# A change to a kernel

A Trainium2 kernel in raw Bass for eight cores. Each change is traced through the code before it is run; then its result is given, and at the end why.

## The inputs

From the reference program:

~~~python
kernel_name = 'mk_sandwich_d1_jaxref_1024_7beb0c'
def setup_inputs(seed: int = 0):
    np.random.seed(seed)
    _w = jnp.asarray
    def _L0_attn_setup():
        import jax, jax.numpy as jnp
        import numpy as np
        NUM_HEADS = 16
        HEAD_DIM = 64
        DIM = NUM_HEADS * HEAD_DIM
        SCALE = HEAD_DIM ** (-0.25)
        key = jax.random.key(seed)
        ks = jax.random.split(key, 6)
        B, L = (2, 2048)
        s = DIM ** (-0.5)
        return {'x': jax.random.normal(ks[0], (B, L, DIM), dtype=jnp.float32), 'Wq': jax.random.normal(ks[1], (DIM, DIM), dtype=jnp.float32) * s, 'Wk': jax.random.normal(ks[2], (DIM, DIM), dtype=jnp.float32) * s, 'Wv': jax.random.normal(ks[3], (DIM, DIM), dtype=jnp.float32) * s, 'Wo': jax.random.normal(ks[4], (DIM, DIM), dtype=jnp.float32) * s, 'bo': jnp.zeros((DIM,), dtype=jnp.float32)}
    _L0_attn_in = _L0_attn_setup()
    def _L0_ffn_setup():
        import jax, jax.numpy as jnp
        import numpy as np
        D_IN, D_HID = (1024, 4096)
        def _ternary(key, shape):
            return jax.random.randint(key, shape, -1, 2).astype(jnp.float32)
        def _tlin(x, w, s):
            return jnp.einsum('bsi,oi->bso', x, w) * s
        key = jax.random.key(seed)
        ks = jax.random.split(key, 12)
        inv = lambda fan: 1.0 / np.sqrt(fan).astype(np.float32)
        return {'x': jax.random.normal(ks[0], (4, 2048, D_IN), dtype=jnp.float32), 'w1_w': _ternary(ks[1], (D_HID, D_IN)), 'w1_s': jax.random.uniform(ks[2], (D_HID,), dtype=jnp.float32) * inv(D_IN), 'w2_w': _ternary(ks[3], (D_HID, D_IN)), 'w2_s': jax.random.uniform(ks[4], (D_HID,), dtype=jnp.float32) * inv(D_IN), 'h1_w': _ternary(ks[5], (D_HID, D_HID)), 'h1_s': jax.random.uniform(ks[6], (D_HID,), dtype=jnp.float32) * inv(D_HID), 'h2_w': _ternary(ks[7], (D_HID, D_HID)), 'h2_s': jax.random.uniform(ks[8], (D_HID,), dtype=jnp.float32) * inv(D_HID), 'w3_w': _ternary(ks[9], (D_IN, D_HID)), 'w3_s': jax.random.uniform(ks[10], (D_IN,), dtype=jnp.float32) * inv(D_HID)}
    _L0_ffn_in = _L0_ffn_setup()
    _d = {
        "L0_attn_x": _L0_attn_in["x"],
        "L0_attn_Wq": _L0_attn_in["Wq"],
        "L0_attn_Wk": _L0_attn_in["Wk"],
        "L0_attn_Wv": _L0_attn_in["Wv"],
        "L0_attn_Wo": _L0_attn_in["Wo"],
        "L0_attn_bo": _L0_attn_in["bo"],
        "L0_ffn_w1_w": _L0_ffn_in["w1_w"],
        "L0_ffn_w1_s": _L0_ffn_in["w1_s"],
        "L0_ffn_w2_w": _L0_ffn_in["w2_w"],
        "L0_ffn_w2_s": _L0_ffn_in["w2_s"],
        "L0_ffn_h1_w": _L0_ffn_in["h1_w"],
        "L0_ffn_h1_s": _L0_ffn_in["h1_s"],
        "L0_ffn_h2_w": _L0_ffn_in["h2_w"],
        "L0_ffn_h2_s": _L0_ffn_in["h2_s"],
        "L0_ffn_w3_w": _L0_ffn_in["w3_w"],
        "L0_ffn_w3_s": _L0_ffn_in["w3_s"],
    }
    _x0 = _d["L0_attn_x"]
    _d["L0_attn_x"] = jax.random.normal(jax.random.fold_in(jax.random.key(seed), 1), (8, 4096, 1024), dtype=_x0.dtype)
    del _x0
    return _d
~~~

## The kernel

This version passes the check below. Parts that the changes do not touch are left out, as marked.

~~~python
import contextlib
import numpy as np
import concourse.bass as bass
import concourse.mybir as mybir
from concourse.bass_utils import run_bass_kernel_spmd
F32 = mybir.dt.float32
BF16 = mybir.dt.bfloat16
I32 = mybir.dt.int32
AF = mybir.ActivationFunctionType
ALU = mybir.AluOpType
EPS = 1e-5
T, D, HID, NHP = 4096, 1024, 4096, 8
DC = D // 128
HC = HID // 128
NU = T // 128
NB = T // 512
NP = NB * NHP
BPP = 16
NK = NP * BPP
NSLOT = 5
def make_order():
    base = []
    def group(key, n):
        base.append(("mm", key, n))
    def point(*what):
        base.append(("at",) + what)
    for u in range(4):
        base.append(("T", u))
    for g in range(NB):
        todo = [("K", 0, g)] + [("V", 0, 4 * g + i) for i in range(4)]
        if g == 0:
            todo.append(("Q", 0, 0))
        for i, key in enumerate(todo):
            group(key, DC)
            if g + 1 < NB and i < 4:
                base.append(("T", 4 * (g + 1) + i))
    late = [("Q", hp, g) for g in (2, 3, 4, 5) for hp in range(NHP)]
    early = [("Q", hp, g) for g in (1, 6, 7) for hp in range(NHP)]
    for key in [("K", 1, g) for g in range(6)]:
        group(key, DC)
    for hp in range(NHP):
        point("pair", hp)
        todo = []
        if hp < NHP - 1:
            todo += [("K", hp + 1, g) for g in range(0 if hp else 6, NB)] + [("Q", hp + 1, 0)]
        if hp < 3:
            todo += [("V", 1, c) for c in range(11 * hp, min(11 * hp + 11, NU))]
        else:
            n = 2 if hp < NHP - 1 else 16
            todo += early[2 * (hp - 3):2 * (hp - 3) + n]
        for key in todo:
            group(key, DC)
    for key in late[:8]:
        group(key, DC)
    late = late[8:]
    for b in range(NB + 1):
        def between(i):
            if b:
                group(("W", b - 1, i // 4, i % 4), HC)
            else:
                for key in late[3 * i:3 * i + 3]:
                    group(key, DC)
        if b < NB:
            point("z", b)
            for oh in range(2):
                for t in range(4):
                    group(("Z", b, oh, t), NHP)
            point("zst", b, 0)
            for i in range(8):
                between(i)
                if i in (2, 3, 4, 5):
                    group(("X", b, i - 2), 1)
                if i < 3:
                    point("zst", b, i + 1)
                if i < 4:
                    point("res", b, i)
                if 1 <= i < 5:
                    point("ln2", b, i - 1)
        else:
            for i in range(8):
                between(i)
            break
        if b:
            point("ln3", b - 1)
        for s in range(HC // 4 + 1):
            if s < HC // 4:
                for i in range(4):
                    group(("U", b, 4 * s + i), DC)
            if s:
                for i in range(4):
                    group(("G", b, 4 * s - 4 + i), DC)
                if b and s <= 4:
                    point("fin", b - 1, s - 1)
        for s in range(2):
            for oc in range(HC):
                group(("H", b, s, oc), HC)
    point("ln3", NB - 1)
    for t in range(4):
        point("fin", NB - 1, t)
    z_at, h_at, pair_at, p = {}, {}, [], 0
    for it in base:
        if it[0] == "mm":
            if it[1][0] == "H" and it[1][2:] == (0, 0):
                h_at[it[1][1]] = p
            p += it[2]
        elif it[:2] == ("at", "z"):
            z_at[it[2]] = p
        elif it[:2] == ("at", "pair"):
            pair_at.append(p)
    fall = []
    lead = 12
    for b in range(NB):
        gap = 16 if b else 10
        end = z_at[b] - lead * gap - 16
        if b == 0:
            to = [pair_at[0]] + [p + 3 * DC for p in pair_at[1:]] + [end]
            for hp in range(NHP):
                fall += [to[hp] + i * (to[hp + 1] - to[hp]) // BPP for i in range(BPP)]
        else:
            n = NHP * BPP - lead
            fall += [h_at[b - 1] + i * (end - h_at[b - 1]) // n for i in range(n)]
        fall += [end + i * gap for i in range(lead)]
    order, p, k = [], 0, 0
    due, after = [], []
    def bursts():
        nonlocal k
        while k < len(fall) and fall[k] <= p:
            order.append(("B", k))
            for a in after:
                order.append(("at", "scale", a))
            after.clear()
            if k >= BPP and k % BPP == 3:
                due.append(k // BPP - 1)
            k += 1
    for it in base:
# ... lines 136 to 143 left out
        for j in range(it[2]):
            n = len(order)
            if k < len(fall) and fall[k] <= p:
                if j > lo:
                    order.append(("mm", it[1], lo, j))
# ... lines 149 to 151 left out
        order.append(("mm", it[1], lo, it[2]))
    assert k == len(fall) and not due and not after
    return order
GROUP_LEN = {"K": DC, "Q": DC, "V": DC, "Z": NHP, "X": 1, "N": 1, "U": DC, "G": DC,
             "H": HC, "W": HC}
def build_program():
    ORDER = make_order()
    FX, EVN, kq, KQ = {}, {}, 0, {}
    n_act = n_dve = 0
    for it in ORDER:
        if it[0] == "mm" and it[3] == GROUP_LEN[it[1][0]]:
            key = it[1]
            FX[key] = len(FX)
            if key[0] in "KQVN":
                n_act += 1
                EVN[key] = n_act
                if key[0] in "KQ":
                    KQ[key] = kq
                    kq += 1
            else:
                n_dve += 1
                EVN[key] = n_dve
    BY_FX = {i: key for key, i in FX.items()}
    WB = {}
    for what in ([("wo", i) for i in range(2)]
                 + [(w, s) for s in range(HC // 4) for w in ("w1", "w2")]
                 + [(w, oc) for w in ("h1", "h2") for oc in range(HC)]
                 + [("w3", i) for i in range(8)]):
        WB[what] = len(WB)
    USES = {}
    SLABS = []
    def slab_of(key, j):
        kind = key[0]
        if kind == "Z":
            return key[1], "wo", key[2]
        if kind == "U":
            return key[1], "w1", key[2] // 4
        if kind == "G":
            return key[1], "w2", key[2] // 4
        if kind == "H":
            return key[1], ("h1", "h2")[key[2]], key[3]
        return key[1], "w3", key[2] * 4 + j // 8
    for it in ORDER:
        if it[0] == "mm" and it[1][0] in "ZUGHW":
            for j in range(it[2], it[3]):
                use = slab_of(it[1], j)
                if use not in USES:
                    USES[use] = len(SLABS)
                    SLABS.append(None)
                SLABS[USES[use]] = (use[1:], it[1], j)
    FIRST = {}
# ... lines 203 to 206 left out
    def keep_block(what):
        return WB[what] % 3 if what[0] not in ("wo", "w3") else 0
    def from_input(n):
        return SLABS[n][1][1] <= keep_block(SLABS[n][0])
    def kept(n):
        return SLABS[n][1][1] == keep_block(SLABS[n][0])
    def n_kept(n):
        return sum(kept(i) for i in range(n % NSLOT, n + 1, NSLOT))
    nc = bass.Bass("TRN2", target_bir_lowering=False)
    x_h = nc.dram_tensor("x", [T, D], F32, kind="ExternalInput").ap()
    wk_h = nc.dram_tensor("Wk", [128, NHP * D], F32, kind="ExternalInput").ap()
    wq_h = nc.dram_tensor("Wq", [128, NHP * D], F32, kind="ExternalInput").ap()
    wv_h = nc.dram_tensor("Wv", [2, 128, DC * 512], F32, kind="ExternalInput").ap()
    bo_h = nc.dram_tensor("bo", [D], F32, kind="ExternalInput").ap()
    w_h = {"wo": nc.dram_tensor("Wo", [2, 128, 4096], F32, kind="ExternalInput").ap()}
    for nm, n in (("w1", HC // 4), ("w2", HC // 4), ("h1", HC), ("h2", HC), ("w3", 8)):
        w_h[nm] = nc.dram_tensor(nm + "w", [n, 128, 4096], F32, kind="ExternalInput").ap()
    scl_h = {nm: nc.dram_tensor(nm + "s", [128, HC], F32, kind="ExternalInput").ap()
             for nm in ("w1", "w2", "h1", "h2")}
    w3s_h = nc.dram_tensor("w3s", [D], F32, kind="ExternalInput").ap()
    out_h = nc.dram_tensor("out", [T, D], F32, kind="ExternalOutput").ap()
    k_s = nc.dram_tensor("k_s", [NHP, 128, T], BF16, kind="Internal").ap()
    q_s = nc.dram_tensor("q_s", [NHP, 128, T], BF16, kind="Internal").ap()
    v_s = nc.dram_tensor("v_s", [NHP, 128, T], BF16, kind="Internal").ap()
    y_s = nc.dram_tensor("y_s", [T, D], F32, kind="Internal").ap()
    wb_s = nc.dram_tensor("wb_s", [len(WB), 128, 4096], BF16, kind="Internal").ap()
    with contextlib.ExitStack() as top:
        top.enter_context(nc.allow_low_precision(reason="bf16 matmul operand staging"))
        base = (nc.sbuf_base + 31) // 32 * 32
        top.enter_context(nc.sbuf_tensor("arena", [128, 207 * 512], BF16))
        def at(name, cols, dt, kb):
            return nc.alloc_sbuf_tensor_at(name, [128, cols], dt, offset=base + int(kb * 1024))
        def sem(name):
            return top.enter_context(nc.semaphore(name))
# ... lines 241 to 246 left out
        oS, rs = at("oS", 512, F32, 54), at("rs", 512, F32, 56)
        oT = at("oT", NHP * 512, BF16, 58)
        lnT = at("lnT", DC * 512, BF16, 66)
        HBa = at("HBa", HC * 512, BF16, 74)
        HBb = at("HBb", HC * 512, BF16, 106)
        ftm = at("ftm", 4 * D, F32, 106)
        zb = [at(f"zb{t}", D, F32, 122 + 4 * t) for t in range(4)]
        tmpg = [at(f"tmpg{i}", 2048, F32, 122 + 8 * i) for i in range(2)]
        slab = [at(f"slab{i}", 4096, BF16, 138 + 8 * i) for i in range(NSLOT)]
        stmp = [at(f"stmp{i}", 2048, BF16, 178 + 4 * i) for i in range(2)]
        htmp = [at(f"htmp{i}", 1024, F32, 178 + 4 * i) for i in range(2)]
        xy = [at(f"xy{i}", D, F32, 186 + 4 * i) for i in range(2)]
        bo_sb, s3b = at("bo_sb", D, F32, 194), at("s3b", D, F32, 198)
        lnT1 = [at(f"lnT1_{g}", DC * 512, BF16, 74 + 8 * g) for g in range(NB)]
        wk, wq = at("wk", NHP * D, BF16, 138), at("wq", NHP * D, BF16, 162)
        wv = at("wv", DC * 512, BF16, 154)
        xr = [at(f"xr{i}", D, F32, 4 * i) for i in range(8)]
        l2tm = [at("l2tm0", D, BF16, 178), at("l2tm1", D, BF16, 180)]
        kst = [at(f"kst{i}", 512, BF16, 182 + i) for i in range(4)]
        vst = [at("vst0", 2048, BF16, 66), at("vst1", 2048, BF16, 70)]
        scl = {nm: at(f"scl_{nm}", HC, F32, 202 + i / 8)
               for i, nm in enumerate(("w1", "w2", "h1", "h2"))}
        ident = at("ident", 128, BF16, 202.5)
        ones = at("ones", 64, BF16, 202.75)
        iden_i = at("iden_i", 128, I32, 203)
        cst = at("cst", 8, F32, 203.5)
        bst1 = at("bst1", 12, F32, 204)
        bstz = at("bstz", 12, F32, 204 + 1 / 16)
# ... lines 275 to 284 left out
        PS = top.enter_context(nc.psum_tensor("PS", [128, 8 * 512], F32))
        def bank(i):
            return PS[:, i * 512:(i + 1) * 512]
        def bank16(i):
            return bank(i).bitcast(BF16)
        def gbank(key):
            return 6 + FX[key] % 2
        iota_done, consts_done = sem("iota_done"), sem("consts_done")
        x_ld = [sem(f"x_ld{i}") for i in range(8)]
        s1_st, s1_v, s1_a, s1_r, ln1_n = (sem("s1_st"), sem("s1_v"), sem("s1_a"), sem("s1_r"),
                                          sem("ln1_n"))
        t1_tr, t1_ev = sem("t1_tr"), sem("t1_ev")
        wk_ld = [sem("wk_ld0"), sem("wk_ld")]
        wq_ld = [sem("wq_ld0"), sem("wq_ld")]
        wv_ld = sem("wv_ld")
        slab_st = [sem(f"slab_st{i}") for i in range(NSLOT)]
        slab_ld = [sem(f"slab_ld{i}") for i in range(NSLOT)]
        g_mm, a_ev, d_ev, w_free = sem("g_mm"), sem("a_ev"), sem("d_ev"), sem("w_free")
        kst_st = [sem(f"kst_st{i}") for i in range(4)]
        vst_st = [sem(f"vst_st{i}") for i in range(2)]
        kv_ld = [sem(f"kv_ld{i}") for i in range(2)]
        s_mm, p_exp, p_sum, o_done, os_ev = (sem("s_mm"), sem("p_exp"), sem("p_sum"),
                                             sem("o_done"), sem("os_ev"))
        os_c = sem("os_c")
        hi_ev, lo_ev, rs_r, o_norm = sem("hi_ev"), sem("lo_ev"), sem("rs_r"), sem("o_norm")
        xy_ld = [sem(f"xy_ld{i}") for i in range(2)]
        xy_use = sem("xy_use")
        c_ld = sem("c_ld")
        z_st, z_v, z_a, z_r, z_n = (sem("z_st"), sem("z_v"), sem("z_a"), sem("z_r"), sem("z_n"))
        l2_st, l2_v, l2_a, l2_r, l2_n = (sem("l2_st"), sem("l2_v"), sem("l2_a"), sem("l2_r"),
                                         sem("l2_n"))
        l3_st, l3_v, l3_a, l3_r, l3_n = (sem("l3_st"), sem("l3_v"), sem("l3_a"), sem("l3_r"),
                                         sem("l3_n"))
        y_st = [sem(f"y_st{t}") for t in range(4)]
        silu_ev, gelu_ev, out_st = sem("silu_ev"), sem("gelu_ev"), sem("out_st")
        def drained(key):
            return (a_ev if key[0] in "KQVN" else d_ev), EVN[key]
        def done(key):
            return g_mm, FX[key] + 1
        def ends(it):
            return it[0] == "mm" and it[3] == GROUP_LEN[it[1][0]]
        def released(n):
            what, key, j = SLABS[n]
            if key[0] == "W" and j % 32 != 31:
                return w_free, key[1] * 6 + key[2] * 3 + j // 8 + 1
            return done(key)
        def x_use(b, t):
            return 8 * b - 4 + t if b else t
        def f_use(b, t):
            return (8 * b + 8 if b < NB - 1 else 8 * NB - 4) + t
        def sync_prog(e):
            for nm in ("w1", "w2", "h1", "h2"):
                e.dma_start(scl[nm][:, :], scl_h[nm]).then_inc(c_ld, 16)
            for u in range(8):
                e.dma_start(xr[u][:, :], x_h[u * 128:(u + 1) * 128, :]).then_inc(x_ld[u], 16)
            def load_pair(i):
                b, hp = divmod(i, NHP)
                if b == 0:
                    for r in range(2):
                        e.wait_ge(vst_st[r], 16 * 4 * (hp // 4 + 1))
                last = max(KQ["Q", hp, b], KQ["K", hp, NB - 1])
                for r in range(4):
                    e.wait_ge(kst_st[r], 16 * len(range(r, last + 1, 4)))
                if i >= 2:
                    e.wait_ge(o_done, i - 1)
                e.dma_start(kT[i % 2][:, :], k_s[hp]).then_inc(kv_ld[i % 2], 16)
                e.dma_start(qT[i % 2][:, :], q_s[hp][:, b * 512:(b + 1) * 512]) \
                    .then_inc(kv_ld[i % 2], 16)
                e.dma_start(vt[i % 2][:, :], v_s[hp]).then_inc(kv_ld[i % 2], 16)
            def load_x(b, t):
                m = x_use(b, t)
                u = 4 * b + t
                if m >= 2:
                    e.wait_ge(xy_use, m - 1)
                e.dma_start(xy[m % 2][:, :], x_h[u * 128:(u + 1) * 128, :]) \
                    .then_inc(xy_ld[m % 2], 16)
            def load_y(b, t):
                m = f_use(b, t)
                u = 4 * b + t
                e.wait_ge(y_st[t], 16 * (b + 1))
                e.wait_ge(xy_use, m - 1)
                e.dma_start(xy[m % 2][:, :], y_s[u * 128:(u + 1) * 128, :]) \
                    .then_inc(xy_ld[m % 2], 16)
            for it in ORDER:
                if it[0] == "T":
                    u = it[1] + 8
                    if u < NU:
                        e.wait_ge(ln1_n, u - 7)
                        e.dma_start(xr[u % 8][:, :], x_h[u * 128:(u + 1) * 128, :]) \
                            .then_inc(x_ld[u % 8], 16)
                    if u == NU + 7:
                        e.dma_start(bo_sb[:, :], bo_h[None, :].to_broadcast([128, D])) \
                            .then_inc(c_ld, 16)
                        e.dma_start(s3b[:, :], w3s_h[None, :].to_broadcast([128, D])) \
                            .then_inc(c_ld, 16)
                elif it[0] == "B":
                    i, s = divmod(it[1], BPP)
                    if i + 1 < NP and s == (11 if i + 1 < NHP else 1):
                        load_pair(i + 1)
                elif it[0] == "mm":
                    key = it[1]
                    if key[0] in "ZUGHW":
                        for j in range(it[2], it[3]):
                            n = USES[slab_of(key, j)]
                            if FIRST[n] == (key, j) and kept(n):
                                e.wait_ge(slab_ld[n % NSLOT], 16 * (n // NSLOT + 1))
                                e.dma_start(wb_s[WB[SLABS[n][0]]], slab[n % NSLOT][:, :]) \
                                    .then_inc(slab_st[n % NSLOT], 16)
                    if not ends(it):
                        continue
                    if key[0] in "KQ":
                        dst = (k_s if key[0] == "K" else q_s)[key[1]]
                        r = KQ[key] % 4
                        e.wait_ge(*drained(key))
                        e.dma_start(dst[:, key[2] * 512:(key[2] + 1) * 512], kst[r][:, :]) \
                            .then_inc(kst_st[r], 16)
                        if key == ("K", 1, 0):
                            load_pair(0)
                    elif key[0] == "V" and key[2] % 4 == 3:
                        half, c = key[1:]
                        e.wait_ge(*drained(key))
                        e.dma_start(
                            v_s[4 * half:4 * half + 4].rearrange("n p c -> p n c")
                            [:, :, (c - 3) * 128:(c + 1) * 128],
                            vst[c // 4 % 2][:, :].rearrange("p (n c) -> p n c", n=4)) \
                            .then_inc(vst_st[c // 4 % 2], 16)
                    elif key[0] == "Z" and key[2:] == (0, 0):
                        load_x(key[1], 0)
                        load_x(key[1], 1)
                    elif key[0] == "W" and key[2:] == (1, 1):
                        load_y(key[1], 0)
                        load_y(key[1], 1)
                elif it[:2] == ("at", "res"):
                    b, t = it[2:]
                    u = 4 * b + t
                    e.wait_ge(xy_use, x_use(b, t) + 1)
                    e.dma_start(y_s[u * 128:(u + 1) * 128, :], zb[t][:, :]).then_inc(y_st[t], 16)
                    if t < 2:
                        load_x(b, t + 2)
                elif it[:2] == ("at", "fin"):
# ... lines 425 to 429 left out
                    if t < 2:
                        load_y(b, t + 2)
            e.wait_ge(out_st, 16 * NU)
        def gpsimd_prog(e):
            e.iota(iden_i[:, :], [[1, 128]], base=0, channel_multiplier=-1) \
                .then_inc(iota_done, 1)
            e.wait_ge(iota_done, 1)
            e.tensor_single_scalar(ident[:, :], iden_i[:, :], 0, ALU.is_equal) \
                .then_inc(consts_done, 1)
            e.memset(ones[:, :], 1.0).then_inc(consts_done, 1)
            e.memset(cst[:, 0:1], EPS).then_inc(consts_done, 1)
            e.dma_start(wk[:, 0:2 * D], wk_h[:, 0:2 * D]).then_inc(wk_ld[0], 16)
            e.dma_start(wv[:, :], wv_h[0]).then_inc(wv_ld, 16)
            e.dma_start(wq[:, 0:D], wq_h[:, 0:D]).then_inc(wq_ld[0], 16)
            e.wait_ge(ln1_n, NU - 6)
            e.dma_start(wk[:, 2 * D:], wk_h[:, 2 * D:]).then_inc(wk_ld[1], 16)
            e.dma_start(wq[:, D:], wq_h[:, D:]).then_inc(wq_ld[1], 16)
            e.wait_ge(*done(("V", 0, NU - 1)))
            e.dma_start(wv[:, :], wv_h[1]).then_inc(wv_ld, 16)
            for n in range(len(SLABS)):
                if n >= NSLOT:
                    e.wait_ge(*released(n - NSLOT))
                    if kept(n - NSLOT):
                        e.wait_ge(slab_st[n % NSLOT], 16 * n_kept(n - NSLOT))
                elif n < 2:
                    e.wait_ge(*done(("K", NHP - 1, NB - 1)))
                elif n == 2:
                    e.wait_ge(*done(("V", 1, NU - 1)))
                else:
                    e.wait_ge(*done(("Q", NHP - 1, 5)))
                what = SLABS[n][0]
                src = w_h[what[0]][what[1]] if from_input(n) else wb_s[WB[what]]
                e.dma_start(slab[n % NSLOT][:, :], src).then_inc(slab_ld[n % NSLOT], 16)
        def tensor_prog(e):
            def weights(key, j):
                n = USES[slab_of(key, j)]
                e.wait_ge(slab_ld[n % NSLOT], 16 * (n // NSLOT + 1))
                return slab[n % NSLOT]
            def group_mm(key, j):
                kind, i = key[0], FX[key]
                out = bank(6 + i % 2)
                last = GROUP_LEN[kind] - 1
                if j == 0 and i >= 2:
                    e.wait_ge(*drained(BY_FX[i - 2]))
                if kind in "KQ":
                    hp, g = key[1:]
                    if j == 0:
                        e.wait_ge(t1_ev, 4 * (g + 1))
                        e.wait_ge((wk_ld if kind == "K" else wq_ld)[hp >= (2 if kind == "K" else 1)],
                                  16)
                    w = wk if kind == "K" else wq
                    lhsT = w[:, hp * D + j * 128:hp * D + (j + 1) * 128]
                    rhs = lnT1[g][:, j * 512:(j + 1) * 512]
                elif kind == "V":
                    half, c = key[1:]
                    if j == 0:
                        e.wait_ge(t1_ev, 4 * (c // 4) + 4)
                        e.wait_ge(wv_ld, 16 * (half + 1))
                    o = j * 512 + c % 4 * 128
                    lhsT = lnT1[c // 4][:, o:o + 128]
                    rhs = wv[:, j * 512:(j + 1) * 512]
                elif kind == "Z":
                    b, oh, t = key[1:]
                    if j == 0 and oh == 0 and t == 0:
                        e.wait_ge(o_norm, NHP * (b + 1))
                    w = weights(key, j) if j == 0 else slab[USES[slab_of(key, j)] % NSLOT]
                    lhsT = oT[:, j * 512 + t * 128:j * 512 + t * 128 + 128]
                    rhs = w[:, j * 512:(j + 1) * 512]
                elif kind in "UG":
                    b, oc = key[1:]
                    if kind == "U" and j == 0 and oc == 0:
                        e.wait_ge(*drained(("X", b, 3)))
                    w = weights(key, j) if j == 0 else slab[USES[slab_of(key, j)] % NSLOT]
                    o = (oc % 4 * DC + j) * 128
                    lhsT, rhs = w[:, o:o + 128], lnT[:, j * 512:(j + 1) * 512]
                elif kind == "H":
                    b, s, oc = key[1:]
                    if oc == 0:
                        if s == 0:
                            e.wait_ge(*drained(("G", b, j)))
                        elif j % 2 == 0:
                            e.wait_ge(gelu_ev, HC * b + j // 2 + 1)
                    w = weights(key, j) if j == 0 else slab[USES[slab_of(key, j)] % NSLOT]
                    src = (HBa, HBb)[s]
                    lhsT, rhs = w[:, j * 128:(j + 1) * 128], src[:, j * 512:(j + 1) * 512]
                elif kind == "W":
                    b, half, t = key[1:]
                    if j == 0 and half == 0 and t == 0:
                        e.wait_ge(gelu_ev, HC * (b + 1))
                    w = weights(key, j) if j % 8 == 0 else slab[USES[slab_of(key, j)] % NSLOT]
                    lhsT = HBa[:, j * 512 + t * 128:j * 512 + t * 128 + 128]
                    rhs = w[:, j % 8 * 512:j % 8 * 512 + 512]
                elif kind == "X":
                    b, t = key[1:]
                    e.wait_ge(l2_n, 4 * b + t + 1)
                    for c in range(DC):
                        tr = e.transpose(bank16(6 + i % 2)[:, c * 128:(c + 1) * 128],
                                         l2tm[t % 2][:, c * 128:(c + 1) * 128], ident[:, :])
                    tr.then_inc(g_mm, 1)
                    return
                else:
                    e.wait_ge(lo_ev, key[1] + 1)
                    for part in range(2):
# ... lines 533 to 543 left out
            def burst(k):
# ... lines 545 to 548 left out
                if k < NK:
                    i, s = divmod(k, BPP)
                    if s == 0:
                        e.wait_ge(kv_ld[i % 2], 48 * (i // 2 + 1))
                    for c in range(2):
                        for m in range(2):
                            for h in range(2):
                                o = (2 * s + c) * 128 + 64 * m
                                mm = e.matmul(
                                    bank(2 * c + h)[64 * m:64 * m + 64, :],
                                    kT[i % 2][64 * h:64 * h + 64, o:o + 64],
                                    qT[i % 2][64 * h:64 * h + 64, :], start=True, stop=True)
                    mm.then_inc(s_mm, 1)
                if k:
                    i, s = divmod(k - 1, BPP)
                    if s == 0 and i:
                        e.wait_ge(os_ev, i)
                    for c in range(2):
                        for h in range(2):
                            for r in range(2):
                                o = (2 * s + c) * 128 + 64 * h
                                mm = e.matmul(
                                    bank(4 + r)[64 * h:64 * h + 64, :],
                                    vt[i % 2][64 * r:64 * r + 64, o:o + 64],
                                    pt[(k - 1) % 3][64 * r:64 * r + 64,
                                                    c * 1024 + h * 512:c * 1024 + h * 512 + 512],
                                    start=(s == 0 and c == 0), stop=(s == BPP - 1 and c == 1))
                    if s == BPP - 1:
                        mm.then_inc(o_done, 1)
            e.wait_ge(consts_done, 3)
            for it in ORDER:
                if it[0] == "T":
                    u = it[1]
                    e.wait_ge(ln1_n, u + 1)
                    if u >= 2:
                        e.wait_ge(t1_ev, u - 1)
                    for j in range(DC):
                        tr = e.transpose(bank16(u % 2)[:, j * 128:(j + 1) * 128],
                                         l2tm[u % 2][:, j * 128:(j + 1) * 128], ident[:, :])
# ... lines 588 to 593 left out
        def scalar_prog(e):
            def rstd(var, tmp, dst, a_sem, a_val, r_sem):
                e.activation(tmp, var, AF.Ln, bias=cst[:, 0:1]).then_inc(a_sem, 1)
                e.wait_ge(a_sem, a_val)
                e.activation(dst, tmp, AF.Exp, scale=-0.5).then_inc(r_sem, 1)
            def rstd_1(u):
                k = u % 4
                e.wait_ge(s1_v, u + 1)
                if u >= 4:
                    e.wait_ge(ln1_n, u - 3)
                rstd(mv1[:, 2 * k + 1:2 * k + 2], rs1[:, 2 * k:2 * k + 1],
                     rs1[:, 2 * k + 1:2 * k + 2], s1_a, u + 1, s1_r)
            def rstd_z(b, t):
                m = 4 * b + t
                e.wait_ge(z_v, m + 1)
                if b:
                    e.wait_ge(z_n, m - 3)
                rstd(mvz[:, 2 * t + 1:2 * t + 2], rsz[:, 2 * t:2 * t + 1],
                     rsz[:, 2 * t + 1:2 * t + 2], z_a, m + 1, z_r)
            def rstd_2(b, t):
                m = 4 * b + t
                e.wait_ge(l2_v, m + 1)
                if b:
                    e.wait_ge(l2_n, m - 3)
                rstd(mv2[:, 2 * t + 1:2 * t + 2], rs2[:, 2 * t:2 * t + 1],
                     rs2[:, 2 * t + 1:2 * t + 2], l2_a, m + 1, l2_r)
            def rstd_3(b):
                e.wait_ge(l3_v, 4 * (b + 1))
                if b:
                    e.wait_ge(l3_n, 4 * b)
                rstd(mv3[:, :].rearrange("p (t k) -> p t k", k=2)[:, :, 1], rs3[:, 0:4],
                     rs3[:, 4:8], l3_a, b + 1, l3_r)
            def silu(b, s):
                m = b * (HC // 4) + s
                e.wait_ge(*drained(("U", b, 4 * s + 3)))
                if s >= 2:
                    e.wait_ge(*drained(("G", b, 4 * s - 5)))
                if b == 0 and s == 1:
                    for r in range(4):
                        e.wait_ge(kst_st[r], 16 * len(range(r, len(KQ), 4)))
                e.activation(stmp[s % 2][:, :], tmpg[s % 2][:, :], AF.Silu).then_inc(silu_ev, 1)
            def gelu(b, s, oc):
                dst = (HBb, HBa)[s]
                e.wait_ge(*drained(("H", b, s, oc)))
                if s == 0 and oc == 1 and b:
                    e.wait_ge(out_st, 16 * 4 * b)
                if s == 1 and oc == 1:
                    e.wait_ge(*done(("H", b, 0, HC - 1)))
                e.activation(dst[:, (oc - 1) * 512:(oc + 1) * 512], htmp[oc // 2 % 2][:, :],
                             AF.Gelu).then_inc(gelu_ev, 1)
# ... lines 644 to 648 left out
            for it in ORDER:
# ... lines 650 to 658 left out
                elif it[0] == "B":
                    k = it[1]
                    if k < NK:
                        e.wait_ge(s_mm, k + 1)
                        if k >= 3:
                            e.wait_ge(p_sum, 2 * (k - 2))
                        e.activation(pt[k % 3][:, :], PS[:, 0:2048], AF.Exp,
                                     scale=0.125).then_inc(p_exp, 1)
                    if late:
                        gelu(*late)
                        late = None
                    n_b -= 1
                elif ends(it):
                    key = it[1]
                    if key[0] in "KQ":
                        m = KQ[key]
                        e.wait_ge(*done(key))
                        if m >= 4:
                            e.wait_ge(kst_st[m % 4], 16 * (m // 4))
                        e.copy(kst[m % 4][:, :], bank(gbank(key))).then_inc(a_ev, 1)
                    elif key[0] == "V":
                        half, c = key[1:]
                        m = half * 8 + c // 4
                        e.wait_ge(*done(key))
                        if m >= 2 and c % 4 == 0:
                            e.wait_ge(vst_st[m % 2], 16 * (m // 2))
# ... lines 685 to 690 left out
                    elif key[0] == "H" and key[3] % 2:
                        if late:
                            gelu(*late)
                        late = key[1:]
                        if n_b == 0 or key[3] == HC - 1:
                            gelu(*late)
                            late = None
                    elif key[0] == "N":
                        i = key[1]
                        e.wait_ge(*done(key))
                        if i:
                            e.wait_ge(o_norm, i)
# ... lines 703 to 711 left out
        def vector_prog(e):
            def stats(bst, src, mv, st_sem, n, v_sem):
                for k in range(2):
                    e.bn_stats(bst[:, 6 * k:6 * k + 6], src[:, k * 512:(k + 1) * 512]) \
                        .then_inc(st_sem, 1)
                e.wait_ge(st_sem, 2 * n + 2)
                e.bn_aggr(mv, bst[:, :].rearrange("p (k c) -> p k c", c=6)).then_inc(v_sem, 1)
            def normalize(dst, src, mean, rstd, done):
                e.tensor_scalar(dst, src, mean, rstd, ALU.subtract, ALU.mult).then_inc(done, 1)
            def stats_1(u):
                k = u % 4
                e.wait_ge(x_ld[u % 8], 16 * (u // 8 + 1))
                if u >= 4:
                    e.wait_ge(ln1_n, u - 3)
                if u:
                    e.wait_ge(s1_v, u)
                stats(bst1, xr[u % 8], mv1[:, 2 * k:2 * k + 2], s1_st, u, s1_v)
            def norm_1(u):
                k = u % 4
                e.wait_ge(s1_r, u + 1)
                if u >= 2:
                    e.wait_ge(t1_tr, u - 1)
                normalize(l2tm[u % 2][:, :], xr[u % 8][:, :], mv1[:, 2 * k:2 * k + 1],
                          rs1[:, 2 * k + 1:2 * k + 2], ln1_n)
            def sums(k, c):
                p = pt[k % 3]
                if k % BPP == 0:
                    if c == 0:
                        e.wait_ge(p_exp, k + 1)
                        if k:
                            e.wait_ge(lo_ev, k // BPP)
                        e.tensor_add(acc[:, :], p[:, 0:1024], p[:, 1024:2048]).then_inc(p_sum, 2)
                else:
                    e.wait_ge(p_exp, k + 1)
                    e.wait_ge(p_sum, 2 * k + c)
                    e.tensor_add(acc[:, :], acc[:, :], p[:, c * 1024:(c + 1) * 1024]) \
                        .then_inc(p_sum, 1)
            def o_out(i):
                e.wait_ge(o_done, i + 1)
                if i:
                    e.wait_ge(o_norm, i)
                e.tensor_copy(oS[:, :], bank(4)).then_inc(os_c, 1)
                e.wait_ge(os_c, i + 1)
                e.tensor_add(oS[:, :], oS[:, :], bank(5)).then_inc(os_ev, 1)
            def sum_hi(i):
                e.wait_ge(p_sum, 2 * BPP * (i + 1))
                if i:
                    e.wait_ge(*done(("N", i - 1)))
                e.tensor_copy(hi[:, :], acc[:, :]).then_inc(hi_ev, 1)
            def sum_lo(i):
                e.wait_ge(hi_ev, i + 1)
                e.tensor_sub(lo[:, :], acc[:, :], hi[:, :]).then_inc(lo_ev, 1)
            def drain(key):
                kind = key[0]
                src = bank(gbank(key))
                e.wait_ge(*done(key))
                if kind == "U":
                    b, oc = key[1:]
                    s = oc // 4
                    if oc % 4 == 0:
                        if s >= 2:
                            e.wait_ge(silu_ev, b * (HC // 4) + s - 1)
                        else:
                            for t in (2 * s, 2 * s + 1):
                                e.wait_ge(y_st[t], 16 * (b + 1))
                                e.wait_ge(l2_n, 4 * b + t + 1)
                    e.tensor_scalar(tmpg[s % 2][:, oc % 4 * 512:oc % 4 * 512 + 512], src,
                                    scl["w1"][:, oc:oc + 1], None, ALU.mult).then_inc(d_ev, 1)
                elif kind == "G":
                    b, oc = key[1:]
# ... lines 782 to 787 left out
                elif kind == "H":
                    b, s, oc = key[1:]
                    n = HC * b + s * (HC // 2) + oc // 2
                    if oc % 2 == 0:
                        if s or oc >= 4:
                            e.wait_ge(gelu_ev, n - 1)
                        elif oc < 4:
                            e.wait_ge(*drained(("G", b, HC - 1)))
                    e.tensor_scalar(htmp[oc // 2 % 2][:, oc % 2 * 512:oc % 2 * 512 + 512], src,
                                    scl[("h1", "h2")[s]][:, oc:oc + 1], None, ALU.mult) \
                        .then_inc(d_ev, 1)
                elif kind == "Z":
                    b, oh, t = key[1:]
                    e.tensor_add(zb[t][:, oh * 512:oh * 512 + 512], src,
                                 bo_sb[:, oh * 512:oh * 512 + 512]).then_inc(d_ev, 1)
                elif kind == "X":
                    b, t = key[1:]
                    dst = lnT[:, :].rearrange("p (j c) -> p j c", c=512) \
                        [:, :, t * 128:(t + 1) * 128]
                    e.tensor_copy(dst, bank16(gbank(key)).rearrange("p (j c) -> p j c", c=128)) \
                        .then_inc(d_ev, 1)
                elif kind == "W":
                    b, half, t = key[1:]
                    m = 4 * b + t
                    f = ftm[:, t * D:(t + 1) * D]
                    e.tensor_mul(f[:, half * 512:half * 512 + 512], src,
                                 s3b[:, half * 512:half * 512 + 512]).then_inc(d_ev, 1)
                    if half:
                        e.wait_ge(*drained(key))
                        if m:
# ... lines 818 to 821 left out
            def stats_z(b, t):
                m = 4 * b + t
                e.wait_ge(*drained(("Z", b, 1, t)))
                if m:
                    e.wait_ge(z_v, m)
                if b:
                    e.wait_ge(z_n, m - 3)
                stats(bstz, zb[t], mvz[:, 2 * t:2 * t + 2], z_st, m, z_v)
# ... lines 830 to 844 left out
            def norm_2(b, t):
                m = 4 * b + t
                e.wait_ge(l2_r, m + 1)
                if t >= 2:
                    e.wait_ge(*done(("X", b, t - 2)))
                normalize(l2tm[t % 2][:, :], zb[t][:, :], mv2[:, 2 * t:2 * t + 1],
                          rs2[:, 2 * t + 1:2 * t + 2], l2_n)
            def finish(b, t):
                m = 4 * b + t
                n = f_use(b, t)
                f = ftm[:, t * D:(t + 1) * D]
                e.wait_ge(l3_r, b + 1)
                normalize(f, f, mv3[:, 2 * t:2 * t + 1], rs3[:, 4 + t:5 + t], l3_n)
                e.wait_ge(l3_n, m + 1)
                e.wait_ge(xy_ld[n % 2], 16 * (n // 2 + 1))
                e.tensor_add(f, f, xy[n % 2][:, :]).then_inc(xy_use, 1)
            stats_1(0)
            stats_1(1)
            for u in range(NU):
                norm_1(u)
                if u + 2 < NU:
                    stats_1(u + 2)
            e.wait_ge(c_ld, 16 * 6)
            rest = None
            for it in ORDER:
                if it[0] == "B":
                    k = it[1]
                    if rest is not None:
                        sums(rest, 1)
                        rest = None
                    if k > NK + 1 or k == 0:
                        continue
                    i, s = divmod(k, BPP)
                    if s == 0:
                        o_out(i - 1)
                        sums(k - 1, 0)
                        sums(k - 1, 1)
                        sum_hi(i - 1)
                    else:
                        if s == 1 and i:
                            sum_lo(i - 1)
                        if k <= NK:
                            sums(k - 1, 0)
                            rest = k - 1
                elif ends(it):
                    if it[1][0] not in "KQVN":
                        drain(it[1])
                    if rest is not None:
                        sums(rest, 1)
                        rest = None
                elif it[:2] == ("at", "scale"):
                    i = it[2]
                    b, hp = divmod(i, NHP)
                    e.wait_ge(rs_r, i + 1)
                    if b:
                        e.wait_ge(*done(("Z", b - 1, 1, 3)))
                    e.tensor_mul(oT[:, hp * 512:(hp + 1) * 512], oS[:, :],
                                 rs[:, :]).then_inc(o_norm, 1)
                elif it[:2] == ("at", "zst"):
# ... lines 904 to 918 left out
def _get_program():
    if not _prog_cache:
        _prog_cache[0] = build_program()
    return _prog_cache[0]
def kernel(**inputs):
    x = np.ascontiguousarray(np.asarray(inputs["L0_attn_x"], dtype=np.float32))
    B = x.shape[0]
    assert x.shape[1:] == (T, D)
    nc = _get_program()
    def arr(k):
        return np.ascontiguousarray(np.asarray(inputs[k], dtype=np.float32))
    def slabs(k, per):
        w = arr(k)
        No, Ni = w.shape
        w = w.reshape(No // (128 * per), per, 128, Ni // 128, 128)
        return np.ascontiguousarray(w.transpose(0, 4, 1, 3, 2)).reshape(
            No // (128 * per), 128, per * Ni)
    def cols(k):
        return np.ascontiguousarray(arr(k).reshape(-1, 128).T)
    def by_cols(k, width):
        w = arr(k).reshape(D // 128, 128, D // width, width)
        return w.transpose(2, 1, 0, 3)
    def by_pair(k):
        return np.ascontiguousarray(by_cols(k, 128).transpose(1, 0, 2, 3)).reshape(128, -1)
    def halves(k):
        return np.ascontiguousarray(by_cols(k, 512)).reshape(2, 128, -1)
# ... lines 945 to 959 left out
~~~

## The check

Each version is built for the chip and then run in the instruction-level simulator with its race detector on. The run must end, and the outputs must be finite and agree with the reference within bounds. A version can fail by a data race, a semaphore race, a deadlock, NaN or inf, wrong values, a read of memory that it has not written, or a refusal by the build. The simulator fills memory that was never written with NaN and refuses most reads of bytes that still belong to an earlier tile. The race detector takes semaphore waits and drains, with what follows from them, as order. Queue order serves between TensorE's matmuls and transposes, except in the row-tile case below; on another engine it does not order a compute instruction's write after an earlier compute instruction's read, whatever the distance. It also counts as data races, when nothing orders them, two engines on one PSUM bank and 32-partition quadrant, reads included; two matmuls from different row tiles of one tiling mode into one bank and quadrant; and two Pool instructions in which different Q7 cores both read or both write the same 16 partitions, the cores being counted from each operand's start partition. A wait on an engine's compute instruction covers its earlier compute instructions. Most reads of SBUF or PSUM bytes last written under another tensor's name are refused, padding included.

## Change 1, to the kernel above

~~~diff
--- before.py
+++ after.py
@@ -34,25 +34,29 @@
             group(key, DC)
             if g + 1 < NB and i < 4:
                 base.append(("T", 4 * (g + 1) + i))
-    late = [("Q", hp, g) for g in (2, 3, 4, 5) for hp in range(NHP)]
-    early = [("Q", hp, g) for g in (1, 6, 7) for hp in range(NHP)]
-    for key in [("K", 1, g) for g in range(6)]:
+    for key in [("K", 1, g) for g in range(NB)]:
         group(key, DC)
+    rest = [("V", 1, c) for c in range(NU)]
+    rest += [("Q", hp, g) for g in range(1, NB) for hp in range(NHP)]
+    n_late = 39
+    late = rest[-n_late:]
+    rest = rest[:-n_late]
+    room = (len(rest) + 9 * (NHP - 2) + 1) / NHP
     for hp in range(NHP):
         point("pair", hp)
-        todo = []
-        if hp < NHP - 1:
-            todo += [("K", hp + 1, g) for g in range(0 if hp else 6, NB)] + [("Q", hp + 1, 0)]
-        if hp < 3:
-            todo += [("V", 1, c) for c in range(11 * hp, min(11 * hp + 11, NU))]
-        else:
-            n = 2 if hp < NHP - 1 else 16
-            todo += early[2 * (hp - 3):2 * (hp - 3) + n]
+        todo = [("Q", hp + 1, 0)] if hp < NHP - 1 else []
+        if hp < NHP - 2:
+            todo += [("K", hp + 2, g) for g in range(NB)]
+        n = len(rest) if hp == NHP - 1 else int(room * (hp + 1) + 0.5) - int(room * hp + 0.5)
+        n = max(n - len(todo), 0) if hp < NHP - 1 else n
+        todo += rest[:n]
+        rest = rest[n:]
         for key in todo:
             group(key, DC)
-    for key in late[:8]:
+    assert not rest
+    for key in late[:15]:
         group(key, DC)
-    late = late[8:]
+    late = late[15:]
     for b in range(NB + 1):
         def between(i):
             if b:
@@ -113,9 +117,8 @@
         gap = 16 if b else 10
         end = z_at[b] - lead * gap - 16
         if b == 0:
-            to = [pair_at[0]] + [p + 3 * DC for p in pair_at[1:]] + [end]
-            for hp in range(NHP):
-                fall += [to[hp] + i * (to[hp + 1] - to[hp]) // BPP for i in range(BPP)]
+            n = NHP * BPP
+            fall += [pair_at[0] + i * (end - pair_at[0]) // n for i in range(n)]
         else:
             n = NHP * BPP - lead
             fall += [h_at[b - 1] + i * (end - h_at[b - 1]) // n for i in range(n)]
@@ -309,7 +312,7 @@
         hi_ev, lo_ev, rs_r, o_norm = sem("hi_ev"), sem("lo_ev"), sem("rs_r"), sem("o_norm")
         xy_ld = [sem(f"xy_ld{i}") for i in range(2)]
         xy_use = sem("xy_use")
-        c_ld = sem("c_ld")
+        c_ld, b_ld = sem("c_ld"), sem("b_ld")
         z_st, z_v, z_a, z_r, z_n = (sem("z_st"), sem("z_v"), sem("z_a"), sem("z_r"), sem("z_n"))
         l2_st, l2_v, l2_a, l2_r, l2_n = (sem("l2_st"), sem("l2_v"), sem("l2_a"), sem("l2_r"),
                                          sem("l2_n"))
@@ -372,14 +375,9 @@
                         e.wait_ge(ln1_n, u - 7)
                         e.dma_start(xr[u % 8][:, :], x_h[u * 128:(u + 1) * 128, :]) \
                             .then_inc(x_ld[u % 8], 16)
-                    if u == NU + 7:
-                        e.dma_start(bo_sb[:, :], bo_h[None, :].to_broadcast([128, D])) \
-                            .then_inc(c_ld, 16)
-                        e.dma_start(s3b[:, :], w3s_h[None, :].to_broadcast([128, D])) \
-                            .then_inc(c_ld, 16)
                 elif it[0] == "B":
                     i, s = divmod(it[1], BPP)
-                    if i + 1 < NP and s == (11 if i + 1 < NHP else 1):
+                    if i + 1 < NP and s == 1:
                         load_pair(i + 1)
                 elif it[0] == "mm":
                     key = it[1]
@@ -446,6 +444,8 @@
             e.dma_start(wq[:, D:], wq_h[:, D:]).then_inc(wq_ld[1], 16)
             e.wait_ge(*done(("V", 0, NU - 1)))
             e.dma_start(wv[:, :], wv_h[1]).then_inc(wv_ld, 16)
+            e.dma_start(bo_sb[:, :], bo_h[None, :].to_broadcast([128, D])).then_inc(b_ld, 16)
+            e.dma_start(s3b[:, :], w3s_h[None, :].to_broadcast([128, D])).then_inc(b_ld, 16)
             for n in range(len(SLABS)):
                 if n >= NSLOT:
                     e.wait_ge(*released(n - NSLOT))
@@ -456,7 +456,7 @@
                 elif n == 2:
                     e.wait_ge(*done(("V", 1, NU - 1)))
                 else:
-                    e.wait_ge(*done(("Q", NHP - 1, 5)))
+                    e.wait_ge(*done(("Q", NHP - 1, NB - 1)))
                 what = SLABS[n][0]
                 src = w_h[what[0]][what[1]] if from_input(n) else wb_s[WB[what]]
                 e.dma_start(slab[n % NSLOT][:, :], src).then_inc(slab_ld[n % NSLOT], 16)
@@ -798,6 +798,8 @@
                         .then_inc(d_ev, 1)
                 elif kind == "Z":
                     b, oh, t = key[1:]
+                    if (b, oh, t) == (0, 0, 0):
+                        e.wait_ge(b_ld, 16 * 2)
                     e.tensor_add(zb[t][:, oh * 512:oh * 512 + 512], src,
                                  bo_sb[:, oh * 512:oh * 512 + 512]).then_inc(d_ev, 1)
                 elif kind == "X":
@@ -864,7 +866,7 @@
                 norm_1(u)
                 if u + 2 < NU:
                     stats_1(u + 2)
-            e.wait_ge(c_ld, 16 * 6)
+            e.wait_ge(c_ld, 16 * 4)
             rest = None
             for it in ORDER:
                 if it[0] == "B":
~~~

### Trace

1. The diff, hunk by hunk.
 - `make_order`: all eight K(1,g) groups now precede pair 0. `rest` is 32 V(1,c) plus 56 Q groups, `n_late = 39`, and pair hp carries Q(hp+1,0), K(hp+2,*) and part of `rest`. `late[:15]` comes before z 0.
 - `fall` for b == 0: 128 bursts spread evenly from `pair_at[0]` to `end`.
 - Semaphores: new `b_ld`.
 - `sync_prog`: the `bo_sb` and `s3b` loads go, and `load_pair(i + 1)` fires at s == 1 for every pair.
 - `gpsimd_prog`: gains those two loads on `b_ld`, and slabs 3 and 4 wait for Q(7,7) instead of Q(7,5).
 - `vector_prog`: Z(0,0,0) waits `b_ld` for 32, and the `c_ld` wait falls from 96 to 64.

2. Group counts. `rest` starts at 32 + 7·8 = 88 and keeps 88 − 39 = 49. `room = (49 + 9·6 + 1)/8 = 13.0`. Pair 0 gets n = int(13.5) − int(0.5) = 13; its todo already holds 1 Q + 8 K = 9, so 4 come from `rest`. Pairs 1 to 5 do the same, 24 in all. Pair 6 has one Q and takes 12, reaching 36. Pair 7 takes the last 13, so `assert not rest` holds. Of `late`, 15 go before z 0 and 24 remain, which `late[3 * i:3 * i + 3]` for i = 0..7 consumes exactly.

3. Do the weight-slab waits still cover the last readers? Slabs 0 and 1 (138–154 KiB) overlie `wk`; K(7,7) is the last K, in pair 5. Slab 2 lies over `wv` (154–162); V(1,31) is the last V. Slabs 3 and 4 lie over `wq` (162–178); the Q list ends with hp = 7, g = 7, so `done(("Q", NHP - 1, NB - 1))` is the last reader of `wq`. In matmul order, Q(7,7) falls in `between(7)` of block 0, ahead of the U groups that need slab 3. The new wait is the right one for that buffer.

4. Constants. `scl` makes four loads, 4·16 = 64, matching `e.wait_ge(c_ld, 16 * 4)`. `bo_sb` (194–198) and `s3b` (198–202) are loaded by two DMAs, 32 on `b_ld`, and no third increment exists. Their destinations are SBUF and their source a DRAM broadcast, with no cast, which is an ordinary copy from the Pool queue. The first reader of `bo_sb` is Z(0,0,0) on Vector, behind `e.wait_ge(b_ld, 16 * 2)`, and the full count means both have landed. `s3b` is first read by W later on the same engine, so the same wait covers it.

5. Burst positions. From pair 0 to z 0 there are 49 + 48 K + 7 Q + 15 late = 119 groups of DC = 8 matmuls, 952 positions. `end = z_at[0] - 12*10 - 16`, so `end - pair_at[0]` = 952 − 136 = 816. Writing P for `pair_at[0]`, fall[k] = P + k·816//128: fall[0] = P, fall[1] = P + 6, fall[2] = P + 12, fall[16] = P + 102, fall[17] = P + 108. Monotone, and it ends at `end`, so the lead bursts follow.

6. Where does B(1) land relative to Q(1,0)? Q(1,0) is the first group of pair 0 and occupies P to P + 8. The printed loop splits a group when `fall[k] <= p`: `if j > lo: order.append(("mm", it[1], lo, j))`. Lines 136–143 and 149–151 are left out, but the split test and the final `order.append(("mm", it[1], lo, it[2]))` are printed. At j = 6 the position is P + 6, so ORDER gets ("mm", Q(1,0), 0, 6) with B(0) ahead of it, then B(1), and only then the ending piece of Q(1,0).

7. What does the sync engine do at B(1)? `divmod(1, 16)` = (0, 1), so the test `s == 1` calls `load_pair(1)`: b = 0, hp = 1. `last = max(KQ["Q", 1, 0], KQ["K", 1, 7])`. In K/Q completion order, K(0,*) and Q(0,0) fill 0–8, K(1,0..7) fill 9–16, and Q(1,0) is 17. So last = 17.

8. For r = 1 the wait is `16 * len(range(1, 18, 4))`: indices 1, 5, 9, 13, 17, giving `kst_st[1] >= 80`. Index 17 is Q(1,0)'s own store. Could another engine issue it? The only printed increment of `kst_st` is in `sync_prog`, at `e.dma_start(dst[:, ...], kst[r][:, :]).then_inc(kst_st[r], 16)`, reached when the loop gets to the ending piece of Q(1,0). That piece comes after B(1) in the same program. At the wait `kst_st[1]` can be at most 64. The sync engine therefore waits for a DMA that only it would issue, further down its own stream.

9. Is hp = 0 a lone boundary case? Pair points sit 13·8 = 104 apart, bursts of a pair 102 apart. For hp = 1, Q(2,0) spans P + 104 to P + 112 and B(17) falls at P + 108, before its end. For hp = 2, Q(3,0) spans P + 208 to P + 216 and B(33) falls at P + 210. The same inversion repeats. Before the change s == 11 left room for Q(hp+1,0) to finish and be stored.

10. The V side of `load_pair`. For b == 0 and hp = 4 it waits `vst_st[r]` for 16·4·2 = 128, that is all 16 V stores. It is called at B(49). By the end of pair 3 only 4·4 = 16 groups of `rest` have been issued, so at most V(1,15) is stored, and V(1,31) is not reached until pair 6. The sync engine issues these stores too, so this would be a second self-wait. For `load_pair(0)`, at K(1,0), half 0 supplies four stores per r and needs 64, which is met.

11. Does anything escape the block? `tensor_prog` at B(16) needs `kv_ld[1] >= 48` from `load_pair(1)`, which never issues. `scalar_prog` soon reaches a `kst` reuse whose store is missing, at `e.wait_ge(kst_st[m % 4], 16 * (m // 4))`. None of these feeds `kst_st[1]`, so every engine drains to a wait.

12. Weighing. Slab reuse and the moved constants are closed by the waits in steps 3 and 4. The first fault is the self-wait of the sync queue in `load_pair(1)` at burst 1, fixed by program order and so present on every schedule. The V(1) wait at burst 49 would repeat it later. The forecast is a run that stops with engines waiting for ever.

Verdict before the run: it deadlocks (chance of passing: 3 in 100).

### Result

The version deadlocked.

~~~text
DeadlockException: Deadlock detected!
simulate(): machine quiescent with 5 timeline(s) still parked — deadlock:
  Core 0: SP waits for an instruction of its own.
  Core 0: SP is stuck at I-253 (EventSemaphore, just before kernel.py:353): kst_st1 (Sem137) is 64 and must be >= 80. SP I-260 (DMACopy, kernel.py:397) would add 16, but comes 7 instructions after this wait, on the same engine; 27 more instructions would add to it.
  Core 0: ACT is stuck at I-61143 (EventSemaphore, just before kernel.py:678): kst_st1 (Sem137) is 64 and must be >= 80. SP I-260 (DMACopy, kernel.py:397) would add 16, but comes 7 instructions after I-253, where SP is stuck; 27 more instructions would add to it.
  Core 0: PL is stuck at I-1489 (EventSemaphore, just before kernel.py:462): g_mm (Sem132) is 55 and must be >= 128. PE I-4098 (Matmult, kernel.py:539) would add 1, but comes 27 instructions after I-4071, where PE is stuck; 1384 more instructions would add to it.
  Core 0: PE is stuck at I-4071 (EventSemaphore, just before kernel.py:539): a_ev (Sem133) is 53 and must be >= 54. ACT I-61144 (TensorCopy, kernel.py:678) would add 1, but comes 1 instruction after I-61143, where ACT is stuck; 202 more instructions would add to it.
  Core 0: DVE is stuck at I-49987 (EventSemaphore, just before kernel.py:747): p_exp (Sem145) is 7 and must be >= 8. ACT I-61147 (Activation, kernel.py:665) would add 1, but comes 4 instructions after I-61143, where ACT is stuck; 1016 more instructions would add to it.
~~~

## Trying a fix

Steps 6 to 8: SP holds `kst_st1` at 64 below 80, and the missing store is its own I-260. Step 10's V wait needs the V(1) groups first. The new order also leaves Q(hp,6) and Q(hp,7), reading `lnT1` under `zb`, until after Z starts.

~~~diff
--- before.py
+++ after.py
@@ -35,8 +35,7 @@
             if g + 1 < NB and i < 4:
                 base.append(("T", 4 * (g + 1) + i))
-    for key in [("K", 1, g) for g in range(NB)]:
+    for key in [("K", 1, g) for g in range(NB)] + [("V", 1, c) for c in range(NU)]:
         group(key, DC)
-    rest = [("V", 1, c) for c in range(NU)]
-    rest += [("Q", hp, g) for g in range(1, NB) for hp in range(NHP)]
+    rest = [("Q", hp, g) for g in (1, 6, 7, 2, 3, 4, 5) for hp in range(NHP)]
     n_late = 39
     late = rest[-n_late:]
@@ -378,5 +377,5 @@
                 elif it[0] == "B":
                     i, s = divmod(it[1], BPP)
-                    if i + 1 < NP and s == 1:
+                    if i + 1 < NP and s == (11 if i + 1 < NHP else 1):
                         load_pair(i + 1)
                 elif it[0] == "mm":
@@ -457,5 +456,5 @@
                     e.wait_ge(*done(("V", 1, NU - 1)))
                 else:
-                    e.wait_ge(*done(("Q", NHP - 1, NB - 1)))
+                    e.wait_ge(*done(("Q", NHP - 1, 5)))
                 what = SLABS[n][0]
                 src = w_h[what[0]][what[1]] if from_input(n) else wb_s[WB[what]]
~~~

From pair 0 to z 0 there are 87 groups, so 560 positions carry 128 bursts. `load_pair(hp + 1)` falls near 70·hp + 48, after Q(hp+1,0) ends at 72·hp + 8. V(1) precedes pair 0. The 17 + 15 Q groups before z 0 include all of g 6 and 7, and Q(7,5) is last, as the slab wait says. The left-out N placement is the main risk, judged small. Chance of passing: 88 in 100.

The patched version passed the check.

The run confirms that the three edits together pass; none was tested alone, and the version was not run on a chip. The patch cures the self-wait, the V half and the `lnT1` overlap. It gives up the uniform `s == 1` trigger and the run of the 32 V(1) groups among bursts, and takes the slab wait back to Q(7,5). The even burst spacing stays. The N placement rested on left-out lines.

## Why change 1 failed

A queue issues in order, so a wait for its own later store is never met; this comes from the code and the message. `s == (11 if i + 1 < NHP else 1)` with bursts spaced pair by pair protected the earlier kernel. The Trainium skill's page on debugging hangs lists unsatisfiable semaphore waits as a hang cause, so a chip would hang too (not run).

The second rule is about overlaid bytes: every reader of a buffer has to be ordered before the write that takes over its bytes. `zb` at 122 to 138 KiB covers `lnT1` for g = 6 and 7, and the earlier order ran those Q groups, as `early`, before z 0.

The trace in hindsight. The forecast of a deadlock was right, and by the true cause; steps 6 to 8 decided it. Step 6 rested partly on left-out split lines, and the order that the message gives for the wait and the store settles that. Step 11 correctly named the ACT wait on `kst` reuse.

Step 10's wait at B(49) recounts correctly but was never reached. In the patched version all V(1) groups precede pair 0, and `load_pair(4)` comes at B(59).

The trace checked the slab buffers but not `zb`. Under the change, the 24 groups left for `between` in block 0 are Q(hp,5), Q(hp,6) and Q(hp,7), and they follow all eight Z groups, whose drains write `zb`. The deadlock hid this. The patched order puts g = 6 and 7 before z 0.

To carry over. When a change moves a prefetch trigger or respaces groups in one merged order, check on the issuing queue that every store the prefetch waits for, if that same queue issues it, stands earlier in that order, computing positions for the first trips and for the pair that needs the second V half. Then check, for each group moved later, that nothing has yet overwritten the bytes it reads.
